# A change to a kernel

A Trainium2 kernel in raw Bass. Each change is traced through the code before it is run; then its result is given, and at the end why.

## The reference

~~~python
import numpy as np
import jax
import jax.numpy as jnp
def _softmax(x, axis=-1):
    return jax.nn.softmax(x, axis=axis)
def _gelu(x):
    return jax.nn.gelu(x, approximate=True)
def _silu(x):
    return jax.nn.silu(x)
def _sigmoid(x):
    return jax.nn.sigmoid(x)
def _layernorm(x, axis=-1, eps=1e-05):
    m = jnp.mean(x, axis=axis, keepdims=True)
    v = jnp.var(x, axis=axis, keepdims=True)
    return (x - m) / jnp.sqrt(v + eps)
def _scatter_add(tgt, idx, src, axis=0):
    return tgt.at[idx].add(src)
def _segment_sum(src, seg, n):
    return jax.ops.segment_sum(src, seg, n)
kernel_name = 'mk_recurrent_d1_jaxref_r4_19575c'
def setup_inputs(seed: int=0):
    np.random.seed(seed)
    _w = jnp.asarray
    def _L0_attn_setup():
        import jax, jax.numpy as jnp
        import numpy as np
        def soft_clamp(x, lo, hi, sharpness):
            c = (hi + lo) / 2.0
            r = (hi - lo) / 2.0
            xn = (x - c) / (r + 1e-08)
            return jnp.tanh(xn * sharpness) / sharpness * r + c
        key = jax.random.key(seed)
        ks = jax.random.split(key, 7)
        B, L, D, N = (2, 512, 256, 16)
        x = jax.random.normal(ks[0], (B, L, D), dtype=jnp.float32)
        Wdt = jax.random.normal(ks[1], (D, D), dtype=jnp.float32) * 0.02
        bdt = jnp.full((D,), -2.0, dtype=jnp.float32)
        WB = jax.random.normal(ks[2], (N, D), dtype=jnp.float32) * (1.0 / np.sqrt(D))
        WC = jax.random.normal(ks[3], (N, D), dtype=jnp.float32) * (1.0 / np.sqrt(D))
        A_log = jax.random.normal(ks[4], (D, N), dtype=jnp.float32) * 0.1
        Dp = jnp.full((D,), 0.1, dtype=jnp.float32)
        return {'x': x, 'Wdt': Wdt, 'bdt': bdt, 'WB': WB, 'WC': WC, 'A_log': A_log, 'Dp': Dp}
    _L0_attn_in = _L0_attn_setup()
    def _L0_ffn_setup():
        import jax, jax.numpy as jnp
        import numpy as np
        import math
        N_EXP = 8
        TOP_K = 2
        CAPACITY_FACTOR = 1.25
        def _capacity(num_tokens):
            cap = math.floor(TOP_K * CAPACITY_FACTOR * num_tokens / N_EXP)
            cap += cap % 2
            return int(cap)
        key = jax.random.key(seed)
        k1, k2, k3, k4 = jax.random.split(key, 4)
        B, C, d = (4, 256, 256)
        x = jax.random.normal(k1, (B, C, d), dtype=jnp.float32)
        w_g = jax.random.normal(k2, (d, N_EXP), dtype=jnp.float32) * 0.02
        c_fc = jax.random.normal(k3, (N_EXP, d, 4 * d), dtype=jnp.float32) * 0.02
        c_proj = jax.random.normal(k4, (N_EXP, 4 * d, d), dtype=jnp.float32) * 0.02
        return {'x': x, 'w_g': w_g, 'c_fc': c_fc, 'c_proj': c_proj}
    _L0_ffn_in = _L0_ffn_setup()
    _d = {'L0_attn_x': _L0_attn_in['x'], 'L0_attn_Wdt': _L0_attn_in['Wdt'], 'L0_attn_bdt': _L0_attn_in['bdt'], 'L0_attn_WB': _L0_attn_in['WB'], 'L0_attn_WC': _L0_attn_in['WC'], 'L0_attn_A_log': _L0_attn_in['A_log'], 'L0_attn_Dp': _L0_attn_in['Dp'], 'L0_ffn_w_g': _L0_ffn_in['w_g'], 'L0_ffn_c_fc': _L0_ffn_in['c_fc'], 'L0_ffn_c_proj': _L0_ffn_in['c_proj']}
    _x0 = _d['L0_attn_x']
    _d['L0_attn_x'] = jax.random.normal(jax.random.fold_in(jax.random.key(seed), 1), (4, 1024, 256), dtype=_x0.dtype)
    del _x0
    return _d
def reference(L0_attn_x, L0_attn_Wdt, L0_attn_bdt, L0_attn_WB, L0_attn_WC, L0_attn_A_log, L0_attn_Dp, L0_ffn_w_g, L0_ffn_c_fc, L0_ffn_c_proj):
    def _L0_attn_ref(x, Wdt, bdt, WB, WC, A_log, Dp):
        import jax, jax.numpy as jnp
        import numpy as np
        def soft_clamp(x, lo, hi, sharpness):
            c = (hi + lo) / 2.0
            r = (hi - lo) / 2.0
            xn = (x - c) / (r + 1e-08)
            return jnp.tanh(xn * sharpness) / sharpness * r + c
        dt = soft_clamp(jax.nn.softplus(x @ Wdt.T + bdt), 0.001, 0.1, 0.5)
        B_param = x @ WB.T
        C_param = x @ WC.T
        A = -jnp.exp(soft_clamp(A_log, -5.0, 5.0, 0.5))
        dt_A = soft_clamp(dt[..., None] * A[None, None], -8.0, 8.0, 0.5)
        dA = jnp.exp(dt_A)
        dB = dt[..., None] * B_param[:, :, None, :]
        dA_t = jnp.moveaxis(dA, 1, 0)
        dB_t = jnp.moveaxis(dB, 1, 0)
        x_t = jnp.moveaxis(x, 1, 0)
        C_t = jnp.moveaxis(C_param, 1, 0)
        h0 = jnp.zeros(x.shape[:1] + (x.shape[2], A.shape[1]), dtype=jnp.float32)
        def step(h, inp):
            dAt, dBt, xt, Ct = inp
            h = dAt * h + dBt * xt[..., None]
            h_norm = jnp.sqrt(jnp.sum(h * h, axis=(1, 2), keepdims=True))
            scale = jnp.minimum(20.0 / (h_norm + 1e-08), 1.0)
            h = h * scale
            y = jnp.einsum('bdn,bn->bd', h, Ct) + Dp * xt
            return (h, y)
        _, ys = jax.lax.scan(step, h0, (dA_t, dB_t, x_t, C_t))
        return jnp.moveaxis(ys, 0, 1)
    def _L0_ffn_ref(x, w_g, c_fc, c_proj):
        import jax, jax.numpy as jnp
        import numpy as np
        import math
        N_EXP = 8
        TOP_K = 2
        CAPACITY_FACTOR = 1.25
        def _capacity(num_tokens):
            cap = math.floor(TOP_K * CAPACITY_FACTOR * num_tokens / N_EXP)
            cap += cap % 2
            return int(cap)
        B, C, d = x.shape
        T = B * C
        cap = _capacity(T)
        xt = x.reshape(T, d)
        logits = xt @ w_g
        top_v, top_i = jax.lax.top_k(logits, TOP_K)
        full = jnp.full_like(logits, -jnp.inf)
        full = full.at[jnp.arange(T)[:, None], top_i].set(top_v)
        probs = jax.nn.softmax(full, axis=-1)
        exp_mask = jax.nn.one_hot(top_i, N_EXP, dtype=jnp.int32)
        exp_mask = jnp.transpose(exp_mask, (1, 0, 2))
        exp_rank = jnp.cumsum(exp_mask.reshape(TOP_K * T, N_EXP), axis=0) - 1
        exp_rank = exp_rank.reshape(TOP_K, T, N_EXP)
        exp_mask = exp_mask * (exp_rank < cap).astype(jnp.int32)
        exp_rank = jnp.sum(exp_mask * exp_rank, axis=-1)
        exp_weights = exp_mask.astype(x.dtype) * probs[None]
        rank_oh = jax.nn.one_hot(exp_rank, cap, dtype=x.dtype)
        cb_weight = jnp.einsum('kte,ktc->tec', exp_weights, rank_oh)
        sec_mask = (cb_weight != 0).astype(x.dtype)
        exp_batches = jnp.einsum('tec,td->ecd', sec_mask, xt)
        h = jax.nn.gelu(jnp.einsum('ecd,edf->ecf', exp_batches, c_fc), approximate=False)
        exp_out = jnp.einsum('ecf,efd->ecd', h, c_proj)
        out = cb_weight.reshape(T, N_EXP * cap) @ exp_out.reshape(N_EXP * cap, d)
        return out.reshape(B, C, d)
    x = L0_attn_x
    xn = _layernorm(x, axis=-1)
    s = _L0_attn_ref(xn, L0_attn_Wdt, L0_attn_bdt, L0_attn_WB, L0_attn_WC, L0_attn_A_log, L0_attn_Dp)
    g = _silu(_L0_ffn_ref(xn, L0_ffn_w_g, L0_ffn_c_fc, L0_ffn_c_proj))
    x = x + s * g
    return x
_drawn_inputs = setup_inputs
def setup_inputs(seed=0):
    import zlib
    import numpy as np
    out = dict(_drawn_inputs(seed))
    spreads = {'L0_attn_bdt': (-2.0, 0.6), 'L0_attn_Dp': (0.10000000149011612, 0.6)}
    factors = {'L0_attn_Wdt': 8.0, 'L0_attn_A_log': 8.0}
    for name, (base, spread) in spreads.items():
        noise = np.random.default_rng([zlib.crc32(name.encode()), seed]).standard_normal(out[name].shape)
        drawn = base * np.exp(spread * noise) if base else spread * noise
        out[name] = jnp.asarray(drawn.astype(out[name].dtype))
    for name, factor in factors.items():
        out[name] = (out[name] * factor).astype(out[name].dtype)
    return out
~~~

## The kernel

This version passes the check below. Parts that the changes do not touch are left out, as marked.

~~~python
from contextlib import ExitStack
import concourse.bass as bass
from concourse import mybir
NB, NT, D, NS = 4, 1024, 256, 16
NE, CAP, FF = 8, 1280, 1024
P = 128
DH = D // P
TOK = NB * NT
TILES = TOK // P
CH = NT // P
HALF = 64
NHALF = NT // HALF
BLK = 16
NBLK = NT // BLK
BPB = P // BLK
QUAD = 4
QPB = BLK // QUAD
RING = 2 * BLK
SLOTS = NE * CAP
TS = 256
TPE = CAP // TS
SC = SLOTS // P
EC = CAP // P
YPAD = 2 * BLK
FC = FF // P
CLAMP = 20.0
DT_LO, DT_HI, SHARP = 0.001, 0.1, 0.5
DT_C, DT_R = (DT_HI + DT_LO) / 2, (DT_HI - DT_LO) / 2
DT_K = DT_R / SHARP
HALVES = NT // HALF
WIN = 2 * QUAD - 1
NG = NB * DH
PREP_BANKS = (4, 5)
CONSTS = 20
def build(nc, x, wdtT, bdt, wb, wc, a_log, dpar, w_g, c_fc, c_proj, out):
    f32, bf16, i32 = mybir.dt.float32, mybir.dt.bfloat16, mybir.dt.int32
    ALU, ACT, AX = mybir.AluOpType, mybir.ActivationFunctionType, mybir.AxisListType
    ctx = ExitStack()
    span = lambda first, count: slice(first, first + count)
    with ctx:
        def sb(name, shape, dt=f32):
            return ctx.enter_context(nc.sbuf_tensor(name, shape, dt))
        def sem(name):
            return ctx.enter_context(nc.semaphore(name))
        xnd = nc.dram_tensor("xnd", (TOK, D), f32, kind="Internal").ap()
        xg = nc.dram_tensor("xg", (SLOTS + P, D), f32, kind="Internal").ap()
        yg = nc.dram_tensor("yg", (SLOTS + P, D), f32, kind="Internal").ap()
        xts = nc.dram_tensor("xts", (CH, P, DH, NB, P), f32, kind="Internal").ap()
        dx = nc.dram_tensor("dx", (NT + YPAD, NB, D), f32, kind="Internal").ap()
        ys = nc.dram_tensor("ys", (NT + YPAD, NB, D), f32, kind="Internal").ap()
        ident = sb("ident", [P, P])
        ones = sb("ones", [P, P])
        bsum = sb("bsum", [P, P])
        winmask = sb("winmask", [P, 8])
        zeros = sb("zeros", [P, 2 * D])
# ... lines 56 to 67 left out
        ARENA = 40816
        arena = sb("arena", [P, ARENA])
        at = [0]
        def take(n):
            at[0] += n
            assert at[0] <= ARENA, at[0]
            return arena[:, at[0] - n:at[0]]
        SD = NB * DH * HALF
# ... lines 76 to 85 left out
        wf = sb("wf", [P, DH, FF])[:, :, :]
        wp = sb("wp", [P, FC, D])[:, :, :]
        ysb = take(P)
        xin = take(P)
        dxt = take(P)
        vv = take(P)
        junk = take(2 * P).rearrange("p (f d) -> p f d", f=2)
        horner = take(2)
# ... lines 94 to 96 left out
        sv = take(RING * 2).rearrange("p (t w) -> p t w", w=2)
        cs = take(2 * BLK).rearrange("p (f t) -> p f t", f=2)
        terms = take(RING * 4).rearrange("p (t w) -> p t w", w=4)
        wdt_sb = take(DH * D).rearrange("p (k m) -> p k m", k=DH)
        wb_sb = take(DH * 32).rearrange("p (k m) -> p k m", k=DH)
        wc_sb = take(DH * 32).rearrange("p (k m) -> p k m", k=DH)
        bdt_sb = take(DH)
        sqb = take(2 * HALF).rearrange("p (f t) -> p f t", f=2)
        sqsum = take(4 * HALF).rearrange("p (f w t) -> p f w t", f=2, w=2)
        gflat = take(4 * NB * D)
        gtail = gflat.rearrange("p (s b d) -> p s b d", s=4, b=NB)
        xch = gflat[:, 0:2 * DH * NB * P].rearrange("p (f k b t) -> p f k b t", f=2, k=DH, b=NB)
        relh = gflat[:, 2 * DH * NB * P:2 * DH * NB * P + SD]
        sqh = gflat[:, 2 * DH * NB * P + SD:2 * DH * NB * P + 2 * SD].rearrange("p (k b t) -> p k b t", k=DH, b=NB)
        xnat = tanhb[:, 1].rearrange("p s t -> p (s t)").rearrange("p (b i d) -> p b i d", b=NB, i=CH)
        xnT = arena[:, 18432:26624].rearrange("p (i k b t) -> p i k b t", i=CH, k=DH, b=NB)
        at2 = [hr_at + RING * P + BLK * NG * WIN]
        def lay(n):
            at2[0] += n
            assert at2[0] <= hr_at + RING * P + BLK * NG * WIN + DH * TS + FC * TS + 2 * D, at2[0]
            return arena[:, at2[0] - n:at2[0]]
        dxn = wf.rearrange("p k f -> p (k f)").rearrange("p (f b d) -> p f b d", f=2, b=NB)
        wg_sb = lay(DH * NE).rearrange("p (k m) -> p k m", k=DH)
        dpb = lay(D)
        stats = lay(2 * NB * 6).rearrange("p (f b s) -> p f b s", f=2, b=NB)
        vare = lay(CH * NB).rearrange("p (i b) -> p i b", i=CH)
        JT = TILES
# ... lines 124 to 151 left out
        pair_in = [flat(wf).rearrange(by_chunk, i=2, b=NB), flat(wp).rearrange(by_chunk, i=2, b=NB), gtail[:, 0:2]]
        on_hid = flat(hid).rearrange(by_chunk, i=2, b=NB)
        on_stage = stage[:, 0].rearrange("p w s -> p (w s)").rearrange("p (b d) -> p b d", b=NB)
        gate = [gtail[:, 2], gtail[:, 3], on_hid[:, 0], on_hid[:, 1], on_stage] + [pair_in[i % 3][:, 0] for i in range(5, CH)]
        diag = [xt.rearrange("p k s -> p (k s)").rearrange("p (w m) -> p w m", w=4),
                yrow.rearrange("p c d -> p (c d)").rearrange("p (w m) -> p w m", w=4)]
        ps = [ctx.enter_context(nc.psum_tensor(f"ps{i}", [P, 512], f32)) for i in range(8)]
        ld_x = [sem(f"ld_x{k}") for k in range(CH)]
        ld_w = sem("ld_w")
        ld_v = sem("ld_v")
        ld_d = sem("ld_d")
        memz = sem("memz")
        padz = sem("padz")
        moe_zero = sem("moe_zero")
        consts = sem("consts")
        stat_chain = sem("stat_chain")
        stat_ready = sem("stat_ready")
        rstd_ready = sem("rstd_ready")
        xn_ready = sem("xn_ready")
# ... lines 171 to 184 left out
        norm_ready = sem("norm_ready")
        xT_out = sem("xT_out")
        xch_in = [sem(f"xch_in{k}") for k in range(2)]
        dxn_ready = sem("dxn_ready")
        dx_done = [sem(f"dx_done{k}") for k in range(2)]
        lg_ps = sem("lg_ps")
        rt_in = sem("rt_in")
        rt_out = sem("rt_out")
# ... lines 193 to 219 left out
        y_done = sem("y_done")
        y_sb = sem("y_sb")
        x_ps = sem("x_ps")
        x_sb = sem("x_sb")
        decay_ready = sem("decay_ready")
        y_out = sem("y_out")
        dx_in = sem("dx_in")
        xrow_in = sem("xrow_in")
        xt_tp = sem("xt_tp")
        xt_in = sem("xt_in")
# ... lines 230 to 243 left out
        o_ready = sem("o_ready")
        o_out = sem("o_out")
        xn_tok = x.rearrange("b (i p) d -> p b i d", p=P)
        dx_tok = dx[YPAD:].rearrange("(i p) b d -> p i b d", p=P)
        ys_tok = ys[YPAD:].rearrange("(i p) b d -> p i b d", p=P)
        out_tok = out.rearrange("b (i p) d -> p b i d", p=P)
        work = []
# ... lines 251 to 256 left out
        QUADS, MOE_AT, MOE_QUADS, COMBINE_AT, LAST_HALF = NT // QUAD, 39, 230, 237, 240
# ... lines 258 to 264 left out
        SEND_AT, FETCH_AT = 12, 930
# ... lines 266 to 272 left out
        def source(h):
            if h < 2:
                return xnT[:, 0, :, :, h * HALF:(h + 1) * HALF]
            return xch[:, h // 2 % 2, :, :, h % 2 * HALF:(h % 2 + 1) * HALF]
# ... lines 277 to 289 left out
        def _(sp):
            for i in range(CH):
                sp.dma_start(xnat[:, :, i, :], xn_tok[:, :, i, :]).then_inc(ld_x[i], 16)
                if i == 0:
                    sp.dma_start(wdt_sb, wdtT.rearrange("(k p) m -> p k m", p=P)).then_inc(ld_w, 16)
            sp.wait_ge(memz, 1)
            sp.dma_start(yg[SLOTS:SLOTS + P, :], zeros[:, 0:D]).then_inc(padz, 16)
            for b in range(NB):
                sp.dma_start(dx[0:YPAD, b, :], zeros[0:YPAD, 0:D]).then_inc(padz, 16)
            def clear(i):
                sp.dma_start(xg[i * NT:(i + 1) * NT, :].rearrange("(r p) d -> p r d", p=P),
                             zeros[:, 0:D].unsqueeze(1).broadcast_to([P, CH, D])).then_inc(moe_zero, 16)
            for i in range(CH):
                clear(i)
                sp.wait_ge(xn_ready, i + 1)
                sp.dma_start(xnd.rearrange("(b i p) d -> p b i d", p=P, i=CH)[:, :, i, :], xnat[:, :, i, :]).then_inc(xn_out, 16)
                sp.wait_ge(dxn_ready, i + 1)
                sp.dma_start(dx_tok[:, i], dxn[:, i % 2]).then_inc(dx_done[i % 2], 16)
                if i >= 1:
                    sp.wait_ge(xt_sb, i + 1)
                    sp.dma_start(xts[i], xnT[:, i]).then_inc(xT_out, 16)
            def load_chunk(i):
                sp.dma_start(xch[:, i % 2], xts[i]).then_inc(xch_in[i % 2], 16)
            sp.wait_ge(xT_out, 16 * (CH - 1))
            load_chunk(1)
            def load_rows(n):
                first, home = homes[n]
                count = home.shape[1]
                sp.dma_start(home, xnd[first * P:(first + count) * P, :].rearrange("(j p) d -> p j d", p=P)).then_inc(tile_in[n], 16)
            sp.wait_ge(padz, 16 * (NB + 1))
            sp.sem_inc(y_out, 1)
            sp.dma_start(dxt, dx[0:BLK, :, :].rearrange("t b (k d) -> (t b k) d", k=DH)).then_inc(dx_in, 16)
            for i in range(CH, SLOTS // NT):
                clear(i)
            for k in range(2):
                sp.wait_ge(dx_done[k], 16 * CH // 2)
            sp.wait_ge(xn_out, 16 * CH)
            load_rows(0)
            sp.wait_ge(route_ready, 1)
            for n in range(1, 6):
                load_rows(n)
            def load_dx(n, at):
                sp.wait_ge(y_done, n + 1)
                sp.dma_start(dxt, dx[at, :, :].rearrange("t b (k d) -> (t b k) d", k=DH)).then_inc(dx_in, 16)
            def store_y(n, at):
                sp.wait_ge(y_sb, n + 1)
                sp.dma_start(ys[at, :, :].rearrange("t b (k d) -> (t b k) d", k=DH), ysb).then_inc(y_out, 16)
            def move_rows(kind, i):
                if kind == "turn" and i == 0:
                    sp.wait_ge(sent, 16 * 2 * TILES)
                    sp.dma_start(xrow[:, :, :], xg[0:TS, :].rearrange("(c p) d -> p c d", p=P)).then_inc(xrow_in, 16)
                if kind == "turn" and i + 1 < NE * TPE:
                    sp.wait_ge(xt_tp, i + 1)
                    sp.dma_start(xrow[:, :, :], xg[(i + 1) * TS:(i + 2) * TS, :].rearrange("(c p) d -> p c d", p=P)).then_inc(xrow_in, 16)
                if kind == "down":
                    sp.wait_ge(ye_sb, i + 2)
                    sp.dma_start(yg[i * TS:(i + 1) * TS, :].rearrange("(c p) d -> p c d", p=P), yrow).then_inc(ye_out, 16)
            for blk in range(NBLK):
                if blk > 0:
                    load_dx(blk, span(blk * BLK, BLK))
                if blk in first_up:
                    m = first_up[blk]
                    if m == 0:
                        sp.wait_ge(sent, 16 * 2 * TILES)
                    sp.wait_ge(mm1_ps, m * (TPE * FC // 2) + 1)
                    sp.dma_start(wf, c_fc[m].rearrange("(k p) f -> p k f", p=P)).then_inc(wf_in, 16)
                    sp.wait_ge(mm2_ps, m * (TPE * 2) + 1)
                    sp.dma_start(wp, c_proj[m].rearrange("(k p) d -> p k d", p=P)).then_inc(wp_in, 16)
                if blk % 8 == 2 and blk // 8 + 2 < CH:
                    i = blk // 8 + 2
                    if i >= 3:
                        sp.wait_ge(du_ready, 4 * 2 * (i - 1))
                    if i >= 2:
                        sp.wait_ge(bc_ps, 2 * (i - 1))
                    load_chunk(i)
                store_y(blk, span(blk * BLK, BLK))
                if blk == 3:
                    sp.wait_ge(sent, 16 * 4)
# ... lines 368 to 371 left out
                    sp.wait_ge(ta_ps, LAST_HALF + 1)
                    for i in range(CH):
                        sp.dma_start(xl[:, i], xn_tok[:, :, i, :]).then_inc(x_in[i], 16)
            load_dx(NBLK, slice(NBLK * BLK, (NBLK + 1) * BLK))
            sp.wait_ge(ta_ps, NT // QUAD + 1)
            for i in range(CH - 1):
                sp.wait_ge(y_out, 16 * (i * BPB + BPB + 2) + 1)
                sp.dma_start(yl[:, i], ys_tok[:, i]).then_inc(y_in[i], 16)
            store_y(NBLK, slice(NBLK * BLK, (NBLK + 1) * BLK))
            load_dx(NBLK + 1, slice((NBLK + 1) * BLK, (NBLK + 2) * BLK))
            store_y(NBLK + 1, slice((NBLK + 1) * BLK, (NBLK + 2) * BLK))
            sp.wait_ge(y_out, 16 * (NBLK + 2) + 1)
            sp.dma_start(yl[:, CH - 1], ys_tok[:, CH - 1]).then_inc(y_in[CH - 1], 16)
            for i in range(CH):
# ... lines 386 to 390 left out
        def _(pool):
            g = nc.gpsimd
            n = [0]
            def made(ins):
                n[0] += 1
                ins.then_inc(consts, 1)
# ... lines 397 to 433 left out
            def send(n):
                j, k = divmod(n, 2)
                first, home = homes[home_of(j)]
                g.indirect_dma_start(out=xg, out_offset=bass.IndirectOffsetOnAxis(ap=slot_of[:, k, j:j + 1], axis=0),
                                     in_=home[:, j - first, :], in_offset=None).then_inc(sent, 16)
            def fetch(n):
                i, k, b = n // 8, n // 4 % 2, n % 4
                g.indirect_dma_start(out=pair_in[i % 3][:, k, b, :], out_offset=None, in_=yg,
                                     in_offset=bass.IndirectOffsetOnAxis(ap=slot_of[:, k, b * CH + i:b * CH + i + 1], axis=0))\
                    .then_inc(g_in[i % 3], 16)
# ... lines 444 to 449 left out
            def scale_of(slot, count):
                pool.wait_ge(m_ready, count)
                g.tensor_tensor(sv[:, slot, 1:2], mx, neghalf[:, 0:1], ALU.pow).then_inc(s_ready, 1)
            def scaled_c(half, ccols, count, blk):
                pool.wait_ge(s_ready, count)
                pool.wait_ge(win_ready, max(1, blk - 1))
                g.tensor_tensor(cs[:, blk % 2], ccols, sv[:, half * BLK:(half + 1) * BLK, 1], ALU.mult).then_inc(cs_ready, 1)
            for step in range(NT):
                kind, n = at_step.get(step, ("", 0))
                if kind == "send":
                    if n == 0:
                        pool.wait_ge(moe_zero, 16 * (SLOTS // NT))
                    else:
                        pool.wait_ge(sent, 16 * n)
                    pool.wait_ge(tile_in[home_of(n // 2)], 16)
                elif kind == "fetch":
                    if n == 0:
                        pool.wait_ge(padz, 16 * (NB + 1))
                        pool.wait_ge(ye_out, 16 * NE * TPE)
                    if n == 2 * 8:
                        pool.wait_ge(norm_ready, HALVES)
                    if n % 8 == 0 and n // 8 >= 3:
                        pool.wait_ge(comb_ps, 2 * (n // 8 - 2))
                scale_of((step - 1) % RING, step + 1 + BLK)
                if step % BLK == 0:
# ... lines 475 to 482 left out
        def _(dve):
            v = nc.vector
            links = [0]
            def link(ins):
                links[0] += 1
                ins.then_inc(stat_chain, 1)
                dve.wait_ge(stat_chain, links[0])
            mvt = mv[:, :, :].rearrange("p (b i) s -> p b i s", b=NB)
            def statistics(i):
                dve.wait_ge(ld_x[i], 16)
                for b in range(NB):
                    last = v.bn_stats(out=stats[:, i % 2, b, :], in_=xnat[:, b, i, :])
                link(last)
                for b in range(NB):
                    last = v.bn_aggr(out=mvt[:, b, i, :], in_=stats[:, i % 2, b, :])
                link(last)
                v.tensor_scalar(vare[:, i, :], mvt[:, :, i, 1], 1e-5, None, ALU.add).then_inc(stat_ready, 1)
            def normalize(i):
                dve.wait_ge(rstd_ready, i + 1)
                for b in range(NB):
                    j = b * CH + i
                    last = v.tensor_scalar(xnat[:, b, i, :], xnat[:, b, i, :], mv[:, j, 0:1], rstd[:, j:j + 1],
                                           ALU.subtract, ALU.mult)
                last.then_inc(xn_ready, 1)
                dve.wait_ge(xn_ready, i + 1)
                if i == 0:
                    dve.wait_ge(ld_d, 16)
                if i >= 2:
                    dve.wait_ge(dx_done[i % 2], 16 * (i // 2))
                v.tensor_tensor(dxn[:, i % 2, :, :], xnat[:, :, i, :], dpb.unsqueeze(1).broadcast_to([P, NB, D]),
                                ALU.mult).then_inc(dxn_ready, 1)
            def add_logs(h, c):
                dve.wait_ge(sp_half, h + 1)
                part = stage[:, h % 2, 0, c * P:(c + 1) * P]
                v.tensor_tensor(part, part, relh[:, c * P:(c + 1) * P], ALU.add).then_inc(sp_ready, 1)
            def add_all_logs(h):
                dve.wait_ge(sp_half, h + 1)
                v.tensor_tensor(stage[:, h % 2, 0, :], stage[:, h % 2, 0, :], relh, ALU.add).then_inc(sp_ready, 4)
            def half_scan_input(h, k):
                dve.wait_ge(th_ready, h + 1)
                dve.wait_ge(x_ps, 4 * h - 4)
                v.scalar_tensor_tensor(stage[:, h % 2, 1, :].rearrange("p (t b k) -> p k b t", b=NB, k=DH)[:, k],
                                       stage[:, h % 2, 0, :].rearrange("p (k b t) -> p k b t", b=NB, k=DH)[:, k],
                                       DT_C / DT_K, source(h)[:, k], ALU.add, ALU.mult).then_inc(du_ready, 2)
            def scan_input(h, c):
                k, pair = c // 2, slice(c % 2 * 2, c % 2 * 2 + 2)
                dve.wait_ge(th_ready, h + 1)
                if h >= 2:
                    dve.wait_ge(x_ps, 4 * h - 4)
                v.scalar_tensor_tensor(stage[:, h % 2, 1, :].rearrange("p (t b k) -> p k b t", b=NB, k=DH)[:, k, pair, :],
                                       stage[:, h % 2, 0, :].rearrange("p (k b t) -> p k b t", b=NB, k=DH)[:, k, pair, :],
                                       DT_C / DT_K, source(h)[:, k, pair, :], ALU.add, ALU.mult).then_inc(du_ready, 1)
            def norm_of_input(h):
                cols = slice(h * HALF, (h + 1) * HALF)
                dve.wait_ge(sums_ready, h + 1)
                v.scalar_tensor_tensor(be[:, cols, 0], sqsum[:, h % 2, 0], 1.0 / CLAMP ** 2, sqsum[:, h % 2, 1], ALU.mult, ALU.mult)\
                    .then_inc(norm_ready, 1)
# ... lines 540 to 559 left out
            def hop(ins):
                hops[0] += 1
                ins.then_inc(rt_chain, 1)
                dve.wait_ge(rt_chain, hops[0])
# ... lines 564 to 637 left out
            def gated(i):
                dve.wait_ge(y_in[i], 16)
                dve.wait_ge(silu_done, 2 * (i + 1))
                v.tensor_tensor(yl[:, i], yl[:, i], gate[i], ALU.mult).then_inc(f_mul, 1)
            def onto_input(i):
                dve.wait_ge(x_in[i], 16)
                dve.wait_ge(f_mul, i + 1)
                v.tensor_tensor(xl[:, i], xl[:, i], yl[:, i], ALU.add).then_inc(o_ready, 1)
# ... lines 646 to 653 left out
        def _(act):
            a = nc.scalar
            links = [0]
            def link(ins):
                links[0] += 1
                ins.then_inc(act_chain, 1)
                act.wait_ge(act_chain, links[0])
            act.dma_start(dpb, dpar.rearrange("(a d) -> a d", a=1).broadcast_to([P, D])).then_inc(ld_d, 16)
            act.dma_start(wb_sb, wb.rearrange("(k p) m -> p k m", p=P)).then_inc(ld_w, 16)
            act.dma_start(wc_sb, wc.rearrange("(k p) m -> p k m", p=P)).then_inc(ld_w, 16)
            act.dma_start(wg_sb, w_g.rearrange("(k p) m -> p k m", p=P)).then_inc(ld_w, 16)
            act.dma_start(alog.rearrange("p (k n) -> p k n", k=DH), a_log.rearrange("(k p) n -> p k n", p=P)).then_inc(ld_v, 16)
            act.dma_start(bdt_sb, bdt.rearrange("(k p) -> p k", p=P), allow_slow_non_contiguous=True).then_inc(ld_v, 16)
            act.wait_ge(ld_v, 32)
            act.wait_ge(consts, CONSTS)
            a.activation(alog, alog, ACT.Tanh, scale=0.1).then_inc(a_tanh, 1)
            act.wait_ge(a_tanh, 1)
            a.activation(alog, alog, ACT.Exp, scale=10.0).then_inc(a_exp, 1)
            a.preload_act_table_set("natural_log_exp_and_others")
            def turned(i):
                act.wait_ge(xt_ps, i + 1)
                for k in range(DH):
                    last = a.activation(xnT[:, i, k].rearrange("p b t -> p (b t)"), ps[k][:, :], ACT.Copy)
                last.then_inc(xt_sb, 1)
            def logs_of(h, bank):
                act.wait_ge(z_ps, h + 1)
                if h >= 1:
                    act.wait_ge(sp_ready, 4 * h)
                flat = stage[:, h % 2, 0, :]
                for k in range(DH):
                    a.activation(relh[:, k * HALF * NB:(k + 1) * HALF * NB], ps[bank][:, k * HALF * NB:(k + 1) * HALF * NB],
                                 ACT.Relu, bias=bdt_sb[:, k:k + 1])
                    last = a.activation(flat[:, k * HALF * NB:(k + 1) * HALF * NB], ps[bank][:, k * HALF * NB:(k + 1) * HALF * NB],
                                        ACT.Abs, bias=bdt_sb[:, k:k + 1])
                last.then_inc(z_used, 1)
                act.wait_ge(z_used, h + 1)
                link(a.activation(flat, flat, ACT.Exp, scale=-1.0))
                a.activation(flat, flat, ACT.Ln, bias=1.0).then_inc(sp_half, 1)
            def soft_clamp(h):
                act.wait_ge(sp_ready, 4 * (h + 1))
                a.activation(stage[:, h % 2, 0, :], stage[:, h % 2, 0, :], ACT.Tanh, bias=dtbias[:, :],
                             scale=SHARP / (DT_R + 1e-8)).then_inc(th_ready, 1)
            def b_and_c_out(h, bank):
                act.wait_ge(bc_ps, h + 1)
                if h >= 2:
                    act.wait_ge(e_ps, h - 1)
                cols = slice(h * HALF, (h + 1) * HALF)
                a.activation(be[:, cols, 1], ps[bank][:, 0:HALF], ACT.Copy, scale=DT_K)
                a.activation(sqb[:, h % 2], ps[bank][:, 0:HALF], ACT.Square, scale=DT_K)
                a.activation(ccol[:, BLK + h * HALF:BLK + (h + 1) * HALF], ps[bank][:, HALF:2 * HALF], ACT.Copy).then_inc(bc_used, 1)
            def squares_of(h):
                act.wait_ge(du_ready, 4 * (h + 1))
                if h == 1:
                    act.wait_ge(e_ps, 1)
                a.activation(sqh, stage[:, h % 2, 1, :].rearrange("p (t b k) -> p k b t", b=NB, k=DH), ACT.Square).then_inc(sq_ready, 1)
            def sums_out(h, bank):
                act.wait_ge(e_ps, h + 1)
                if h >= 2:
                    act.wait_ge(norm_ready, h - 1)
                a.activation(sqsum[:, h % 2].rearrange("p w t -> p (w t)"), ps[bank][:, 2 * HALF:4 * HALF], ACT.Copy).then_inc(sums_ready, 1)
            def tanh_ops(f, first, count):
                src = stage[:, f, 0, :].rearrange("p (k b t) -> p b k t", b=NB, k=DH)
                dst = tanhb[:, f, :, :].rearrange("p (b k n) t -> p b k n t", b=NB, k=DH)
                for c in range(first, first + count):
                    k, n_ = divmod(c, NS)
                    last = a.activation(dst[:, :, k, n_, :], src[:, :, k, :], ACT.Tanh, scale=a16[:, c:c + 1], bias=a16c[:, c:c + 1])
                return last
            def decay_op(f, c):
                part = tanhb[:, f, :, c * BLK:(c + 1) * BLK]
                a.activation(part, part, ACT.Exp, scale=16.0).then_inc(decay_ready, 1)
# ... lines 724 to 727 left out
            logs_of(1, PREP_BANKS[1])
            turned(3)
            b_and_c_out(0, PREP_BANKS[0])
            turned(4)
            b_and_c_out(1, PREP_BANKS[1])
            soft_clamp(0)
            soft_clamp(1)
# ... lines 735 to 757 left out
            def inputs_out_of_psum(n):
                act.wait_ge(x_ps, n + 1)
                a.activation(xin, ps[3][:, P:2 * P], ACT.Copy).then_inc(x_sb, 1)
            inputs_out_of_psum(0)
            def windows(n):
                act.wait_ge(cs_ready, n)
                act.wait_ge(y_done, n + 1)
                for c in range(NG):
                    last = a.activation(win[:, :, QUAD - 1, c], cs[:, n % 2], ACT.Copy, scale=winmask[:, c:c + 1])
                last.then_inc(win_ready, 1)
            def y_out_of_psum(n):
                act.wait_ge(y_done, n + 2)
                act.wait_ge(y_out, n * 16 + 1)
                a.activation(ysb, ps[3][:, 0:P], ACT.Copy).then_inc(y_sb, 1)
            def weights_of(n):
                if n >= 2:
                    act.wait_ge(comb_ps, n - 1)
                for w in range(4):
                    col = (n % 2 * 2 + w // 2) * CH + n // 2
                    last = a.activation(diag[n % 2][:, w, :], ident[:, :], ACT.Copy, scale=wsel[:, w % 2, col:col + 1])
                last.then_inc(dg_ready, 1)
            def gate_of(n):
                act.wait_ge(comb_ps, n + 1)
                a.activation(gate[n // 2][:, n % 2 * 2:n % 2 * 2 + 2, :].rearrange("p b d -> p (b d)"), ps[4 + n % 2][:, :],
                             ACT.Silu).then_inc(silu_done, 1)
            for blk in range(NBLK):
                half, f = blk % 2, blk // 4 % 2
                act.wait_ge(q_ready, blk * BLK + 1)
                if blk % 4 == 0:
                    act.wait_ge(norm_ready, blk // 4 + 1)
                a.activation(terms[:, half * BLK:(half + 1) * BLK, 2:4], be[:, span(blk * BLK, BLK), :],
                             ACT.Copy).then_inc(be_stage, 1)
                for q in range(QPB):
# ... lines 791 to 841 left out
                    if blk + 4 < NBLK and quad % 16 < 15:
                        if blk % 4 == 0 and q == 0:
                            act.wait_ge(th_ready, blk // 4 + 2)
                            act.wait_ge(ta_ps, blk // 4 * (HALF // QUAD) + 1)
                            if blk == 0:
                                act.wait_ge(xn_out, 16 * CH)
                                act.wait_ge(dxn_ready, CH)
                        first = 32 * (quad % 16) // 15
                        last = tanh_ops(1 - f, first, 32 * (quad % 16 + 1) // 15 - first)
                        if quad % 16 == 14:
# ... lines 852 to 856 left out
                            decay_op(1 - f, c)
                    if q == 2 and blk < 3:
                        decay_op(0, blk + 1)
                    if blk == 0 and q == 1:
                        logs_of(2, 6)
                    if blk == 0 and q == 2:
                        b_and_c_out(2, 6)
# ... lines 864 to 873 left out
        def _(pe):
# ... lines 875 to 877 left out
            def turn(i):
                pe.wait_ge(xn_ready, i + 1)
                if i >= 1:
                    pe.wait_ge(xt_sb, i)
                for k in range(DH):
                    for b in range(NB):
                        last = t.transpose(ps[k][:, b * P:(b + 1) * P], xnat[:, b, i, k * P:(k + 1) * P], ident[:, :])
                last.then_inc(xt_ps, 1)
            def logits(i):
                for b in range(NB):
                    j = b * CH + i
                    for k in range(DH):
                        last = t.matmul(ps[6][:, j * NE:(j + 1) * NE], xnT[:, i, k, b, :], wg_sb[:, k, :],
                                        start=k == 0, stop=k == DH - 1)
                return last
            def time_rates(h, bank):
                for w in range(DH):
                    for k in range(DH):
                        last = t.matmul(ps[bank][:, w * NB * HALF:(w + 1) * NB * HALF], wdt_sb[:, k, w * P:(w + 1) * P], source(h)[:, k],
                                        start=k == 0, stop=k == DH - 1)
                last.then_inc(z_ps, 1)
            def b_and_c(h, bank):
                pe.wait_ge(z_used, h + 1)
                for w, sbw in enumerate((wb_sb, wc_sb)):
                    for b in range(NB):
                        for k in range(DH):
                            last = t.matmul(ps[bank][32 * b:32 * b + 32, w * HALF:(w + 1) * HALF], sbw[:, k, :], source(h)[:, k, b, :],
                                            start=k == 0, stop=k == DH - 1)
                last.then_inc(bc_ps, 1)
            def sums_of_squares(h, bank):
                pe.wait_ge(bc_used, h + 1)
                pe.wait_ge(sq_ready, h + 1)
                for b in range(NB):
                    for k in range(DH):
                        t.matmul(ps[bank][32 * b:32 * b + 32, 2 * HALF:3 * HALF], ones[:, 0:32], sqh[:, k, b, :],
                                 start=k == 0, stop=k == DH - 1)
                t.matmul(ps[bank][:, 3 * HALF:4 * HALF], bsum[:, :], sqb[:, h % 2], start=True, stop=True).then_inc(e_ps, 1)
# ... lines 915 to 939 left out
            def turn_rows():
                for k in range(DH):
                    for c in range(2):
                        last = t.transpose(ps[6][:, k * TS + c * P:k * TS + (c + 1) * P], xrow[:, c, k * P:(k + 1) * P], ident[:, :])
                return last
            def turn_inputs(f, block_):
                c = block_ * P
                return t.transpose(ps[3][:, P:2 * P], stage[:, f, 1, c:c + P], ident[:, :])
            turn_inputs(0, 0).then_inc(x_ps, 1)
            waiting = [rt_out, 1]
            def after_evictions():
                pe.wait_ge(*waiting)
            def output(n, count, half):
                pe.wait_ge(win_ready, n + 1)
                pe.wait_ge(h_ready, count)
                pe.wait_ge(dx_in, (n + 1) * 16)
                t.matmul(ps[3][:, 0:P], ident[:, :], dxt, start=True, stop=False)
                for j in range(QUAD):
                    for c in range(QPB):
                        step = c * QUAD + j
                        last = t.matmul(ps[3][32 * c:32 * c + 32, 0:P],
                                        win[:, step, QUAD - 1 - j:2 * QUAD - 1 - j, :].rearrange("p c g -> p (c g)"),
                                        hr[:, half * BLK + step, :], start=False, stop=j == QUAD - 1)
                last.then_inc(y_done, 1)
# ... lines 964 to 1051 left out
def kernel(**inputs):
# ... lines 1053 to 1056 left out
    def state_columns(w):
        wt = _np.transpose(w)
        return _np.ascontiguousarray(_np.concatenate([wt] * DH, axis=1))
# ... lines 1060 to 1073 left out
    for name, a in laid.items():
        a = _np.ascontiguousarray(a)
        arrays[f"in_{name}"] = a
        args.append(nc.dram_tensor(f"in_{name}", a.shape, _mybir.dt.from_np(a.dtype), kind="ExternalInput").ap())
    out = nc.dram_tensor("out_0", (NB, NT, D), _mybir.dt.float32, kind="ExternalOutput").ap()
# ... lines 1079 to 1082 left out
~~~

## The check

Each version is built for the chip and then run in the instruction-level simulator with its race detector on. The run must end, and the outputs must be finite and agree with the reference within bounds. A version can fail by a data race, a semaphore race, a deadlock, NaN or inf, wrong values, a read of memory that it has not written, or a refusal by the build. The simulator fills memory that was never written with NaN and refuses most reads of bytes that still belong to an earlier tile.

## Change 1, to the kernel above

~~~diff
--- before.py
+++ after.py
@@ -46,7 +46,6 @@
         xg = nc.dram_tensor("xg", (SLOTS + P, D), f32, kind="Internal").ap()
         yg = nc.dram_tensor("yg", (SLOTS + P, D), f32, kind="Internal").ap()
         xts = nc.dram_tensor("xts", (CH, P, DH, NB, P), f32, kind="Internal").ap()
-        dx = nc.dram_tensor("dx", (NT + YPAD, NB, D), f32, kind="Internal").ap()
         ys = nc.dram_tensor("ys", (NT + YPAD, NB, D), f32, kind="Internal").ap()
         ident = sb("ident", [P, P])
         ones = sb("ones", [P, P])
@@ -87,7 +86,6 @@
         wp = sb("wp", [P, FC, D])[:, :, :]
         ysb = take(P)
         xin = take(P)
-        dxt = take(P)
         vv = take(P)
         junk = take(2 * P).rearrange("p (f d) -> p f d", f=2)
         horner = take(2)
@@ -97,17 +95,22 @@
         sv = take(RING * 2).rearrange("p (t w) -> p t w", w=2)
         cs = take(2 * BLK).rearrange("p (f t) -> p f t", f=2)
         terms = take(RING * 4).rearrange("p (t w) -> p t w", w=4)
+        prep_at = at[0]
         wdt_sb = take(DH * D).rearrange("p (k m) -> p k m", k=DH)
         wb_sb = take(DH * 32).rearrange("p (k m) -> p k m", k=DH)
         wc_sb = take(DH * 32).rearrange("p (k m) -> p k m", k=DH)
         bdt_sb = take(DH)
         sqb = take(2 * HALF).rearrange("p (f t) -> p f t", f=2)
         sqsum = take(4 * HALF).rearrange("p (f w t) -> p f w t", f=2, w=2)
+        prep_space = arena[:, prep_at:prep_at + NB * D]
+        assert at[0] - prep_at >= NB * D
+        dsb = take(DH)
         gflat = take(4 * NB * D)
         gtail = gflat.rearrange("p (s b d) -> p s b d", s=4, b=NB)
         xch = gflat[:, 0:2 * DH * NB * P].rearrange("p (f k b t) -> p f k b t", f=2, k=DH, b=NB)
         relh = gflat[:, 2 * DH * NB * P:2 * DH * NB * P + SD]
         sqh = gflat[:, 2 * DH * NB * P + SD:2 * DH * NB * P + 2 * SD].rearrange("p (k b t) -> p k b t", k=DH, b=NB)
+        dnat = gflat[:, 3 * NB * D:4 * NB * D].rearrange("p (f s) -> p f s", f=2)
         xnat = tanhb[:, 1].rearrange("p s t -> p (s t)").rearrange("p (b i d) -> p b i d", b=NB, i=CH)
         xnT = arena[:, 18432:26624].rearrange("p (i k b t) -> p i k b t", i=CH, k=DH, b=NB)
         at2 = [hr_at + RING * P + BLK * NG * WIN]
@@ -115,9 +118,7 @@
             at2[0] += n
             assert at2[0] <= hr_at + RING * P + BLK * NG * WIN + DH * TS + FC * TS + 2 * D, at2[0]
             return arena[:, at2[0] - n:at2[0]]
-        dxn = wf.rearrange("p k f -> p (k f)").rearrange("p (f b d) -> p f b d", f=2, b=NB)
         wg_sb = lay(DH * NE).rearrange("p (k m) -> p k m", k=DH)
-        dpb = lay(D)
         stats = lay(2 * NB * 6).rearrange("p (f b s) -> p f b s", f=2, b=NB)
         vare = lay(CH * NB).rearrange("p (i b) -> p i b", i=CH)
         JT = TILES
@@ -152,14 +153,13 @@
         pair_in = [flat(wf).rearrange(by_chunk, i=2, b=NB), flat(wp).rearrange(by_chunk, i=2, b=NB), gtail[:, 0:2]]
         on_hid = flat(hid).rearrange(by_chunk, i=2, b=NB)
         on_stage = stage[:, 0].rearrange("p w s -> p (w s)").rearrange("p (b d) -> p b d", b=NB)
-        gate = [gtail[:, 2], gtail[:, 3], on_hid[:, 0], on_hid[:, 1], on_stage] + [pair_in[i % 3][:, 0] for i in range(5, CH)]
+        gate = [gtail[:, 2], prep_space.rearrange("p (b d) -> p b d", b=NB), on_hid[:, 0], on_hid[:, 1], on_stage] + [pair_in[i % 3][:, 0] for i in range(5, CH)]
         diag = [xt.rearrange("p k s -> p (k s)").rearrange("p (w m) -> p w m", w=4),
                 yrow.rearrange("p c d -> p (c d)").rearrange("p (w m) -> p w m", w=4)]
         ps = [ctx.enter_context(nc.psum_tensor(f"ps{i}", [P, 512], f32)) for i in range(8)]
         ld_x = [sem(f"ld_x{k}") for k in range(CH)]
         ld_w = sem("ld_w")
         ld_v = sem("ld_v")
-        ld_d = sem("ld_d")
         memz = sem("memz")
         padz = sem("padz")
         moe_zero = sem("moe_zero")
@@ -185,8 +185,7 @@
         norm_ready = sem("norm_ready")
         xT_out = sem("xT_out")
         xch_in = [sem(f"xch_in{k}") for k in range(2)]
-        dxn_ready = sem("dxn_ready")
-        dx_done = [sem(f"dx_done{k}") for k in range(2)]
+        dn_ready = sem("dn_ready")
         lg_ps = sem("lg_ps")
         rt_in = sem("rt_in")
         rt_out = sem("rt_out")
@@ -223,7 +222,6 @@
         x_sb = sem("x_sb")
         decay_ready = sem("decay_ready")
         y_out = sem("y_out")
-        dx_in = sem("dx_in")
         xrow_in = sem("xrow_in")
         xt_tp = sem("xt_tp")
         xt_in = sem("xt_in")
@@ -244,7 +242,6 @@
         o_ready = sem("o_ready")
         o_out = sem("o_out")
         xn_tok = x.rearrange("b (i p) d -> p b i d", p=P)
-        dx_tok = dx[YPAD:].rearrange("(i p) b d -> p i b d", p=P)
         ys_tok = ys[YPAD:].rearrange("(i p) b d -> p i b d", p=P)
         out_tok = out.rearrange("b (i p) d -> p b i d", p=P)
         work = []
@@ -294,17 +291,12 @@
                     sp.dma_start(wdt_sb, wdtT.rearrange("(k p) m -> p k m", p=P)).then_inc(ld_w, 16)
             sp.wait_ge(memz, 1)
             sp.dma_start(yg[SLOTS:SLOTS + P, :], zeros[:, 0:D]).then_inc(padz, 16)
-            for b in range(NB):
-                sp.dma_start(dx[0:YPAD, b, :], zeros[0:YPAD, 0:D]).then_inc(padz, 16)
             def clear(i):
                 sp.dma_start(xg[i * NT:(i + 1) * NT, :].rearrange("(r p) d -> p r d", p=P),
                              zeros[:, 0:D].unsqueeze(1).broadcast_to([P, CH, D])).then_inc(moe_zero, 16)
             for i in range(CH):
-                clear(i)
                 sp.wait_ge(xn_ready, i + 1)
                 sp.dma_start(xnd.rearrange("(b i p) d -> p b i d", p=P, i=CH)[:, :, i, :], xnat[:, :, i, :]).then_inc(xn_out, 16)
-                sp.wait_ge(dxn_ready, i + 1)
-                sp.dma_start(dx_tok[:, i], dxn[:, i % 2]).then_inc(dx_done[i % 2], 16)
                 if i >= 1:
                     sp.wait_ge(xt_sb, i + 1)
                     sp.dma_start(xts[i], xnT[:, i]).then_inc(xT_out, 16)
@@ -316,21 +308,15 @@
                 first, home = homes[n]
                 count = home.shape[1]
                 sp.dma_start(home, xnd[first * P:(first + count) * P, :].rearrange("(j p) d -> p j d", p=P)).then_inc(tile_in[n], 16)
-            sp.wait_ge(padz, 16 * (NB + 1))
+            sp.wait_ge(padz, 16)
             sp.sem_inc(y_out, 1)
-            sp.dma_start(dxt, dx[0:BLK, :, :].rearrange("t b (k d) -> (t b k) d", k=DH)).then_inc(dx_in, 16)
-            for i in range(CH, SLOTS // NT):
+            for i in range(SLOTS // NT):
                 clear(i)
-            for k in range(2):
-                sp.wait_ge(dx_done[k], 16 * CH // 2)
             sp.wait_ge(xn_out, 16 * CH)
             load_rows(0)
             sp.wait_ge(route_ready, 1)
             for n in range(1, 6):
                 load_rows(n)
-            def load_dx(n, at):
-                sp.wait_ge(y_done, n + 1)
-                sp.dma_start(dxt, dx[at, :, :].rearrange("t b (k d) -> (t b k) d", k=DH)).then_inc(dx_in, 16)
             def store_y(n, at):
                 sp.wait_ge(y_sb, n + 1)
                 sp.dma_start(ys[at, :, :].rearrange("t b (k d) -> (t b k) d", k=DH), ysb).then_inc(y_out, 16)
@@ -345,8 +331,6 @@
                     sp.wait_ge(ye_sb, i + 2)
                     sp.dma_start(yg[i * TS:(i + 1) * TS, :].rearrange("(c p) d -> p c d", p=P), yrow).then_inc(ye_out, 16)
             for blk in range(NBLK):
-                if blk > 0:
-                    load_dx(blk, span(blk * BLK, BLK))
                 if blk in first_up:
                     m = first_up[blk]
                     if m == 0:
@@ -361,6 +345,7 @@
                         sp.wait_ge(du_ready, 4 * 2 * (i - 1))
                     if i >= 2:
                         sp.wait_ge(bc_ps, 2 * (i - 1))
+                        sp.wait_ge(dn_ready, 2 * (i - 1))
                     load_chunk(i)
                 store_y(blk, span(blk * BLK, BLK))
                 if blk == 3:
@@ -372,13 +357,11 @@
                     sp.wait_ge(ta_ps, LAST_HALF + 1)
                     for i in range(CH):
                         sp.dma_start(xl[:, i], xn_tok[:, :, i, :]).then_inc(x_in[i], 16)
-            load_dx(NBLK, slice(NBLK * BLK, (NBLK + 1) * BLK))
             sp.wait_ge(ta_ps, NT // QUAD + 1)
             for i in range(CH - 1):
                 sp.wait_ge(y_out, 16 * (i * BPB + BPB + 2) + 1)
                 sp.dma_start(yl[:, i], ys_tok[:, i]).then_inc(y_in[i], 16)
             store_y(NBLK, slice(NBLK * BLK, (NBLK + 1) * BLK))
-            load_dx(NBLK + 1, slice((NBLK + 1) * BLK, (NBLK + 2) * BLK))
             store_y(NBLK + 1, slice((NBLK + 1) * BLK, (NBLK + 2) * BLK))
             sp.wait_ge(y_out, 16 * (NBLK + 2) + 1)
             sp.dma_start(yl[:, CH - 1], ys_tok[:, CH - 1]).then_inc(y_in[CH - 1], 16)
@@ -464,7 +447,7 @@
                     pool.wait_ge(tile_in[home_of(n // 2)], 16)
                 elif kind == "fetch":
                     if n == 0:
-                        pool.wait_ge(padz, 16 * (NB + 1))
+                        pool.wait_ge(padz, 16)
                         pool.wait_ge(ye_out, 16 * NE * TPE)
                     if n == 2 * 8:
                         pool.wait_ge(norm_ready, HALVES)
@@ -504,13 +487,6 @@
                     last = v.tensor_scalar(xnat[:, b, i, :], xnat[:, b, i, :], mv[:, j, 0:1], rstd[:, j:j + 1],
                                            ALU.subtract, ALU.mult)
                 last.then_inc(xn_ready, 1)
-                dve.wait_ge(xn_ready, i + 1)
-                if i == 0:
-                    dve.wait_ge(ld_d, 16)
-                if i >= 2:
-                    dve.wait_ge(dx_done[i % 2], 16 * (i // 2))
-                v.tensor_tensor(dxn[:, i % 2, :, :], xnat[:, :, i, :], dpb.unsqueeze(1).broadcast_to([P, NB, D]),
-                                ALU.mult).then_inc(dxn_ready, 1)
             def add_logs(h, c):
                 dve.wait_ge(sp_half, h + 1)
                 part = stage[:, h % 2, 0, c * P:(c + 1) * P]
@@ -658,13 +634,13 @@
                 links[0] += 1
                 ins.then_inc(act_chain, 1)
                 act.wait_ge(act_chain, links[0])
-            act.dma_start(dpb, dpar.rearrange("(a d) -> a d", a=1).broadcast_to([P, D])).then_inc(ld_d, 16)
             act.dma_start(wb_sb, wb.rearrange("(k p) m -> p k m", p=P)).then_inc(ld_w, 16)
             act.dma_start(wc_sb, wc.rearrange("(k p) m -> p k m", p=P)).then_inc(ld_w, 16)
             act.dma_start(wg_sb, w_g.rearrange("(k p) m -> p k m", p=P)).then_inc(ld_w, 16)
             act.dma_start(alog.rearrange("p (k n) -> p k n", k=DH), a_log.rearrange("(k p) n -> p k n", p=P)).then_inc(ld_v, 16)
             act.dma_start(bdt_sb, bdt.rearrange("(k p) -> p k", p=P), allow_slow_non_contiguous=True).then_inc(ld_v, 16)
-            act.wait_ge(ld_v, 32)
+            act.dma_start(dsb, dpar.rearrange("(k p) -> p k", p=P), allow_slow_non_contiguous=True).then_inc(ld_v, 16)
+            act.wait_ge(ld_v, 48)
             act.wait_ge(consts, CONSTS)
             a.activation(alog, alog, ACT.Tanh, scale=0.1).then_inc(a_tanh, 1)
             act.wait_ge(a_tanh, 1)
@@ -701,6 +677,11 @@
                 a.activation(be[:, cols, 1], ps[bank][:, 0:HALF], ACT.Copy, scale=DT_K)
                 a.activation(sqb[:, h % 2], ps[bank][:, 0:HALF], ACT.Square, scale=DT_K)
                 a.activation(ccol[:, BLK + h * HALF:BLK + (h + 1) * HALF], ps[bank][:, HALF:2 * HALF], ACT.Copy).then_inc(bc_used, 1)
+            def skip_of(h):
+                for k in range(DH):
+                    last = a.activation(dnat[:, h % 2].rearrange("p (t b k) -> p k b t", b=NB, k=DH)[:, k], source(h)[:, k],
+                                        ACT.Copy, scale=dsb[:, k:k + 1])
+                last.then_inc(dn_ready, 1)
             def squares_of(h):
                 act.wait_ge(du_ready, 4 * (h + 1))
                 if h == 1:
@@ -728,6 +709,8 @@
             logs_of(1, PREP_BANKS[1])
             turned(3)
             b_and_c_out(0, PREP_BANKS[0])
+            skip_of(0)
+            skip_of(1)
             turned(4)
             b_and_c_out(1, PREP_BANKS[1])
             soft_clamp(0)
@@ -777,6 +760,8 @@
                     last = a.activation(diag[n % 2][:, w, :], ident[:, :], ACT.Copy, scale=wsel[:, w % 2, col:col + 1])
                 last.then_inc(dg_ready, 1)
             def gate_of(n):
+                if n == 2:
+                    act.wait_ge(norm_ready, HALVES)
                 act.wait_ge(comb_ps, n + 1)
                 a.activation(gate[n // 2][:, n % 2 * 2:n % 2 * 2 + 2, :].rearrange("p b d -> p (b d)"), ps[4 + n % 2][:, :],
                              ACT.Silu).then_inc(silu_done, 1)
@@ -845,7 +830,6 @@
                             act.wait_ge(ta_ps, blk // 4 * (HALF // QUAD) + 1)
                             if blk == 0:
                                 act.wait_ge(xn_out, 16 * CH)
-                                act.wait_ge(dxn_ready, CH)
                         first = 32 * (quad % 16) // 15
                         last = tanh_ops(1 - f, first, 32 * (quad % 16 + 1) // 15 - first)
                         if quad % 16 == 14:
@@ -857,6 +841,8 @@
                             decay_op(1 - f, c)
                     if q == 2 and blk < 3:
                         decay_op(0, blk + 1)
+                    if q == 2 and blk % 4 == 1 and 2 <= (blk + 3) // 4 < HALVES:
+                        skip_of((blk + 3) // 4)
                     if blk == 0 and q == 1:
                         logs_of(2, 6)
                     if blk == 0 and q == 2:
@@ -952,8 +938,12 @@
             def output(n, count, half):
                 pe.wait_ge(win_ready, n + 1)
                 pe.wait_ge(h_ready, count)
-                pe.wait_ge(dx_in, (n + 1) * 16)
-                t.matmul(ps[3][:, 0:P], ident[:, :], dxt, start=True, stop=False)
+                if n < 2:
+                    t.matmul(ps[3][:, 0:P], ident[:, :], zeros[:, 0:P], start=True, stop=False)
+                else:
+                    h, c = divmod(n - 2, HALF // BLK)
+                    pe.wait_ge(dn_ready, h + 1)
+                    t.matmul(ps[3][:, 0:P], dnat[:, h % 2, c * P:(c + 1) * P], ident[:, :], start=True, stop=False)
                 for j in range(QUAD):
                     for c in range(QPB):
                         step = c * QUAD + j
~~~

### Trace

1. The hunks, in order.
- DRAM `dx`, SBUF `dxt`, `dxn`, `dpb`, and semaphores `ld_d`, `dxn_ready`, `dx_done`, `dx_in` go. `dn_ready` arrives.
- `prep_space` aliases `wdt_sb` through `sqsum`; `dsb` (2 columns) is taken; `dnat` is the last 1024 columns of `gflat`.
- `gate[1]` moves from `gtail[:, 3]` to `prep_space`.
- SP: the pad writes to `dx` go, all `clear(i)` calls move after `padz`, `load_dx` goes, and `load_chunk` gains a `dn_ready` wait.
- Pool: the `padz` threshold becomes 16.
- DVE: `normalize` loses the `dxn` product and its waits.
- ACT: `dsb` is loaded, the `ld_v` wait becomes 48, `skip_of` is new, `gate_of(2)` gains a wait, and the `dxn_ready` wait goes.
- PE: `output` seeds PSUM from `zeros` or from `dnat`.

2. Space and aliases inside `gflat`. `xch` takes 2·2·4·128 = 2048 columns (0..2047), `relh` 512 (2048..2559), `sqh` 512 (2560..3071), and `dnat` 3072..4095 as two slots of 512. These are disjoint. `pair_in[2]` is `gtail[:, 0:2]`, columns 0..2047, and `gate[0]` is 2048..3071. `dnat` therefore meets no gate or pair buffer that is printed. The `homes` list is left out, so whether a row home used `gtail[:, 3]` cannot be read.

3. Arena totals. The takes lose 128 columns (`dxt`) and gain 2, and `lay` loses 256, so neither assert can newly fire. The prep region is 512 + 64 + 64 + 2 + 128 + 256 = 1026, at least 1024, so the new assert holds. The fixed slice `arena[:, 18432:26624]` is not relative to `at`; takes up to `xin` do not move, and those after move down by 128 columns (by 126 after `dsb`). Most start well behind hundreds of hidden columns; the printed fixed range belongs to the early part, since `stage` and `tanhb` sizes (2048 + 16384) reach exactly 18432.

4. Does `dnat` hold what `dxt` held? `skip_of(h)` writes view `(t b k)` as `p k b t` at `[:, k]`, from `source(h)[:, k]`, shape [128, 4, 64] on both sides, scaled by `dsb[:, k:k+1]`. Column t·8 + b·2 + k then holds Dp·xn for 128 features. `output` takes columns c·128..c·128+127, 16 tokens, as stationary and `ident` as moving, giving the transpose: row (t b k), column feature. That is the row order of the old `dx` load. For n = 2, `divmod(0, 4)` is (0, 0); n = 33 gives h = 7, c = 3; n = 65 gives (15, 3). `ys` has a 32-row pad, so n addresses token block n − 2. The values agree; n = 0 and 1 use zeros as the pad rows did.

5. `dsb`: three DMAs on `ld_v` give 48, and ACT waits for all 48 before its first activation. The layout `(k p) -> p k` matches `k`. Closed.

6. Reads by `skip_of(0)` and `skip_of(1)`. The source is `xnT[:, 0]`, written by ACT's `turned(0)`. PE's rates for h = 0 read it, and ACT's `logs_of(0)` waits `z_ps`; the PE-side wait on `xt_sb` is in left-out lines, but the same PE read needs it. `b_and_c_out(0)`, just before, waits `bc_ps`. The ACT write is thus complete.

7. Later trips. The condition `blk % 4 == 1` with h = (blk+3)//4 gives blk 5 → h 2, blk 9 → h 3, blk 29 → h 8, blk 57 → h 15; blk 61 gives 16, excluded. Who orders ACT after the chunk DMA? `logs_of(2, 6)` at blk 0 waits `z_ps` 3, which PE increments after reading the same chunk. Later calls sit in left-out lines, but `squares_of` needs the same half well before its use.

8. Reload of `xch`. At blk 8(i−2)+2 SP waits `dn_ready` 2(i−1). i = 2: 2, met in preparation. i = 3: 4, met by `skip_of(3)` at blk 9, reload at blk 10. i = 7: 12, met by `skip_of(11)` at blk 41, reload at blk 42. The read is closed and no cycle forms, since SP's wait trails ACT by one block and chunk i's first use lies later.

9. Overwrite of a `dnat` slot. `skip_of(h)` at blk 4h − 3 replaces half h − 2, whose last reader is `output(4(h−2)+5)` = `output(4h−3)`, numbered like the current block. Has it finished? `y_out_of_psum(n)` waits `y_done` n + 2 for output n, and `windows(n)` waits n + 1, so `windows(blk+1)` waits for exactly this output. The ring argument agrees: `RING = 2 * BLK`, so block n writes the hr half that `output(n)` reads (block n − 2), and the output must end before block n's states land. At q = 2, ACT is past `q_ready` blk·16 + 1. The call positions (lines 791 to 841) are left out; the printed structure supports the order.

10. Is `dn_ready` early enough? Output 4h + 2 needs `skip_of(h)`, issued at blk 4h − 3, more than a block ahead. No deadlock appears.

11. `gate[1]` over prep. `gate_of(2)` waits `norm_ready` 16. That follows `sums_ready` 16, `e_ps` 16, and PE's last reads of `wdt_sb`, `wb_sb`, `wc_sb` and `sqb`; DVE's read of `sqsum` is the increment itself. `bdt_sb` is read by ACT earlier, before `z_used`. Pool's fetch 16 already waits the same value, and blk 60 needs it too, so no new hang.

12. Removed waits. The ACT `dxn_ready` wait protected DVE's read of `xnat`, now gone; `xn_out` covers the store and `xt_ps` the transposes. `wf` loses `dxn`, so the `dx_done` waits guard nothing left. `padz` now has one DMA, 16, at all its printed waiters. `clear` still posts 10 DMAs, so send's 160 is reachable.

13. `zeros` as a PE operand. `dx_in` formerly carried SP's `memz` order to PE. Now `output(0)` has only `win_ready` and `h_ready`. The writer of `zeros` and PE's opening waits are left out. PE needs the Pool constants `ident`, `ones` and `bsum` anyway, so an opening wait on `consts` is likely, though whether it covers `zeros` is unseen.

14. Weighing. The riskiest new access is ACT's overwrite of a `dnat` slot against PE's last read; `act.wait_ge(y_done, n + 1)` in `windows` closes it if it is reached by then. The `zeros` read is second. No certain fault is found; the forecast is a pass, with a data race as the alternative.

Verdict before the run: it passes the check (chance of passing: 73 in 100).

### Result

The version passed the check.

## Why change 1 passed

A near version produced NaN or inf:

~~~text
NonfiniteError: xg has 57088 nan elements, 87.109375%
~~~

From that version to this one:

~~~diff
--- before.py
+++ after.py
@@ -163,4 +163,5 @@
         memz = sem("memz")
         padz = sem("padz")
+        moe_zero = sem("moe_zero")
         consts = sem("consts")
         stat_chain = sem("stat_chain")
@@ -291,4 +292,7 @@
             sp.wait_ge(memz, 1)
             sp.dma_start(yg[SLOTS:SLOTS + P, :], zeros[:, 0:D]).then_inc(padz, 16)
+            def clear(i):
+                sp.dma_start(xg[i * NT:(i + 1) * NT, :].rearrange("(r p) d -> p r d", p=P),
+                             zeros[:, 0:D].unsqueeze(1).broadcast_to([P, CH, D])).then_inc(moe_zero, 16)
             for i in range(CH):
                 sp.wait_ge(xn_ready, i + 1)
@@ -307,4 +311,6 @@
             sp.wait_ge(padz, 16)
             sp.sem_inc(y_out, 1)
+            for i in range(SLOTS // NT):
+                clear(i)
             sp.wait_ge(xn_out, 16 * CH)
             load_rows(0)
@@ -435,5 +441,7 @@
                 kind, n = at_step.get(step, ("", 0))
                 if kind == "send":
-                    if n > 0:
+                    if n == 0:
+                        pool.wait_ge(moe_zero, 16 * (SLOTS // NT))
+                    else:
                         pool.wait_ge(sent, 16 * n)
                     pool.wait_ge(tile_in[home_of(n // 2)], 16)
~~~

The kernel moves every clear of `xg` behind `sp.wait_ge(padz, 16)`, and the easiest loss there is a slot row that no token fills. `for i in range(SLOTS // NT): clear(i)` issues 10 clears of 1024 rows, covering all 10240 slots. Pool's first send waits `moe_zero` at 16·10 = 160, so no scattered row can be overwritten by a later zero. SP reads `xg` into `xrow` only after `sent` reaches 16·2·32 = 1024.

The near version lacks `clear`, its calls and the wait. Its message counts 57088 NaN of 65536 elements: a view of 256 rows of 256, the shape of one `xg[...TS...]` read. 57088 / 256 = 223 rows were never written and 33 were. This is likely a partly filled tile; the message does not name which. The rule comes from the check: never-written memory is NaN, and a scatter fills only the rows it names.

The new `dnat` path also holds: `skip_of(h)` at block 4h − 3 replaces the half last read by `output(4h − 3)`, and `load_chunk` waits `dn_ready`. The simulator reported no race there; the chip was not run.

The trace in hindsight. The forecast was right. Steps 4, 8 and 9 carry the new `dnat` path, and their counts hold: `divmod(31, 4)` is (7, 3), and chunk 7's wait of 12 is met by `skip_of(11)` at block 41.

Step 12 touched the place where the near version broke, but it showed only that 160 is reachable, not that all 10240 rows need zeros.

Step 9 rested on left-out call positions and on a `y_done` offset of one that no printed line sets. Steps 2 (`homes`), 3 (sizes of `stage` and `tanhb`), 6, 7 and 13 also leaned on unseen lines. The pass settles, for the simulator, the doubts over `homes`, `zeros` and the slot overwrite.

To carry over. When a change moves or thins the zeroing of a scatter target that is later read in whole tiles, count that the clears cover every row that is read and that the first scatter waits for all of them.
